# A change to a kernel

A Trainium2 kernel in raw Bass. Each change is traced through the code before it is run; then its result is given, and at the end why.

## The inputs

From the reference program:

~~~python
kernel_name = 'mk_macaron_d1_jaxref_r4_a1d12e'
_drawn_inputs = setup_inputs
def setup_inputs(seed: int=0):
    np.random.seed(seed)
    _w = jnp.asarray
    def _L0_attn_setup():
        import jax, jax.numpy as jnp
        import numpy as np
        D_MODEL = 512
        key = jax.random.key(seed)
        kx, kw, kb = jax.random.split(key, 3)
        B, T, D = (4, 1024, D_MODEL)
        x = jax.random.normal(kx, (B, T, D), dtype=jnp.float32)
        scale = 1.0 / np.sqrt(D)
        W = jax.random.uniform(kw, (D, 3 * D), dtype=jnp.float32, minval=-scale, maxval=scale)
        b = jax.random.uniform(kb, (3 * D,), dtype=jnp.float32, minval=-scale, maxval=scale)
        return {'x': x, 'W': W, 'b': b}
    _L0_attn_in = _L0_attn_setup()
    def _L0_ffn_setup():
        import jax, jax.numpy as jnp
        import numpy as np
        EPS = 1e-06
        Q_B = 128.0
        def layer_norm(x):
            mean = jnp.mean(x, axis=-1, keepdims=True)
            var = jnp.var(x, axis=-1, keepdims=True)
            return (x - mean) / jnp.sqrt(var + EPS)
        def absmax_quant(x):
            gamma = jnp.max(jnp.abs(x), axis=-1, keepdims=True)
            x_hat = jnp.clip(x * Q_B / gamma, -Q_B + EPS, Q_B - EPS)
            return x_hat * gamma / Q_B
        def ternarize_weights(w):
            gamma = jnp.mean(jnp.abs(w))
            return jnp.sign(jnp.round(w / (gamma + EPS))) * gamma
        def bitlinear(x, w):
            xn = layer_norm(x)
            x_hat = xn + jax.lax.stop_gradient(absmax_quant(xn) - xn)
            w_hat = w + jax.lax.stop_gradient(ternarize_weights(w) - w)
            return jnp.einsum('bsd,od->bso', x_hat, w_hat)
        key = jax.random.key(seed)
        k1, k2, k3 = jax.random.split(key, 3)
        B, S, D = (4, 512, 512)
        x = jax.random.normal(k1, (B, S, D), dtype=jnp.float32)
        w_fc = jax.random.normal(k2, (4 * D, D), dtype=jnp.float32) / np.sqrt(D)
        w_proj = jax.random.normal(k3, (D, 4 * D), dtype=jnp.float32) / np.sqrt(4 * D)
        return {'x': x, 'w_fc': w_fc, 'w_proj': w_proj}
    _L0_ffn_in = _L0_ffn_setup()
    _d = {'L0_attn_x': _L0_attn_in['x'], 'L0_attn_W': _L0_attn_in['W'], 'L0_attn_b': _L0_attn_in['b'], 'L0_ffn_w_fc': _L0_ffn_in['w_fc'], 'L0_ffn_w_proj': _L0_ffn_in['w_proj']}
    _x0 = _d['L0_attn_x']
    _d['L0_attn_x'] = jax.random.normal(jax.random.fold_in(jax.random.key(seed), 1), (2, 2048, 512), dtype=_x0.dtype)
    del _x0
    return _d
def setup_inputs(seed=0):
    import zlib
    import numpy as np
    out = dict(_drawn_inputs(seed))
    spreads = {}
    factors = {'L0_attn_b': 8.0}
    for name, (base, spread) in spreads.items():
        noise = np.random.default_rng([zlib.crc32(name.encode()), seed]).standard_normal(out[name].shape)
        drawn = base * np.exp(spread * noise) if base else spread * noise
        out[name] = jnp.asarray(drawn.astype(out[name].dtype))
    for name, factor in factors.items():
        out[name] = (out[name] * factor).astype(out[name].dtype)
    return out
~~~

## The kernel

This version passes the check below. Parts that the changes do not touch are left out, as marked.

~~~python
from contextlib import ExitStack
import concourse.bass as bass
from concourse import mybir
F32 = mybir.dt.float32
F16 = mybir.dt.float16
ALU = mybir.AluOpType
ACT = mybir.ActivationFunctionType
AX = mybir.AxisListType
P = 128
EPS_LN = 1e-5
EPS_BIT = 1e-6
XS = 2048.0
US = 1024.0
GS = 2.0 ** -5
TS = GS * US
def wait(eng, sem, value):
    if isinstance(value, int) and value <= 0:
        return
    eng.wait_ge(sem, value)
def macaron_kernel(nc, x, WT, W, b, wfT, wpT, out):
    NB, T, D = x.shape
    F = wfT.shape[1]
    DC = D // P
    FB = F // P
    SUB = 4
    TOK = SUB * P
    NT = NB * T // TOK
    TPB = T // TOK
    LAG = 4
    STEPS = FB
    NS = NT * SUB
# ... lines 32 to 38 left out
    with ExitStack() as ctx:
        def sb(name, shape, dt=F32):
            return ctx.enter_context(nc.sbuf_tensor(name, shape, dt))
        def sem(name):
            return ctx.enter_context(nc.semaphore(name))
        X = sb("X", [P, NS, D])
# ... lines 45 to 47 left out
        qT = sb("qT", [P, 2, 2, DC, P], F16)
        G2 = sb("G2", [P, LAG, 2, TOK], F16)
        U = sb("U", [P, 2, 2, DC, D], F16)
        Gacc = sb("Gacc", [P, DC, D])
# ... lines 52 to 61 left out
        scratch = sb("scratch", [P, 10240])
        def region(a, n, dt=F32):
            r = scratch[:, a:a + n]
            return r.bitcast(dt) if dt != F32 else r
        hl = region(0, 2048, F16).rearrange("p (h s d) -> p h s d", h=2, s=SUB)
        hlA = region(2048, 2048, F16).rearrange("p (h s d) -> p h s d", h=2, s=SUB)
        hlQ = region(4096, 2048, F16).rearrange("p (h s d) -> p h s d", h=2, s=SUB)
        gf = region(6144, 1024).rearrange("p (r t) -> p r t", r=2)
        sq = region(7168, 1024).rearrange("p (r t) -> p r t", r=2)
        vb = region(8192, 1024).rearrange("p (r t) -> p r t", r=2)
        ub = region(9216, 1024).rearrange("p (r t) -> p r t", r=2)
        sums = G2[:].rearrange("p a h t -> p (a h t)").bitcast(F32).rearrange("p (r t) -> p r t", r=4)
        Wst = [region(a, 1536).rearrange("p (j d) -> p j d", j=3) for a in (2048, 0)]
        GH = region(6144, 2048, F16).rearrange("p (h c d) -> p h c d", h=2, c=DC)
        term = [region(a, 512) for a in (3584, 1536, 9216)]
        wf_st = X[:, 4 * SUB:8 * SUB, :].rearrange("p (c s) d -> p c (s d)", c=DC)
        wp_st = [X[:, 2 * SUB:4 * SUB, :], region(2048, 4096).rearrange("p (c d) -> p c d", d=D)]
        WT_st = X[:, 4 * SUB:6 * SUB, :]
        W_st = X[:, 6 * SUB:8 * SUB, :].rearrange("p (c j) d -> p c j d", c=DC)
        def small(name, *shape):
            return sb(name, [P, *shape])
        st = small("st", SUB, 6)
# ... lines 84 to 96 left out
        mu = small("mu", DC)
        bcol = small("bcol", 12)
        acol, babs, ra, bn, raS = (small(n, 8) for n in ("acol", "babs", "ra", "bn", "raS"))
        red = small("red", 24)
# ... lines 101 to 103 left out
        def bank(name):
            return ctx.enter_context(nc.psum_tensor(name, [P, 512], F32))
        H = [bank("H0"), bank("H1")]
        A = [bank(f"A{s}") for s in range(SUB)]
        S = [bank("S0"), bank("S1")]
        QB = S + H
# ... lines 110 to 113 left out
        s_wst = [sem("Wchunk_loaded0"), sem("Wchunk_loaded1")]
# ... lines 115 to 122 left out
        ub_chain, ub_diag, ub_row, ub_prod, ub_hi, ub_lo = (
            sem(n) for n in ("u_chain", "u_diag", "u_row", "u_prod", "u_hi", "u_lo"))
        ln_stat, ln_aggr, ln_pre, ln_pow, ln_r, ln_v, ln_hi, ln_lo = (
            {k: sem(f"{n}{k}") for k in "FAQ"} for n in
            ("ln_stat", "ln_aggr", "ln_pre", "ln_pow", "ln_r", "ln_v", "ln_hi", "ln_lo"))
        ln_mean = {k: sem(f"ln_mean{k}") for k in "FA"}
        t_ready, t_saved = sem("t_ready"), sem("t_saved")
        h_ready, gelu_done, sq_done, hi_done, lo_done, acc_done, acc_one, proj_done = (
            sem(n) for n in ("h_ready", "gelu_done", "sq_done", "hi_done", "lo_done", "acc_done",
                             "acc_one", "proj_done"))
        stat_ready, post_step, post_pre, post_pow, p_sub, x_pre, x_sub = (
            sem(n) for n in ("stat_ready", "post_step", "post_pre", "post_pow", "p_sub", "x_pre", "x_sub"))
        gram_ready, gram_saved = sem("gram_ready"), sem("gram_saved")
        mu_saved = sem("mu_saved")
        qt_ready, qt_saved, q_ready, q_mul, q_add, q_saved = (
            sem(n) for n in ("qt_ready", "qt_saved", "q_ready", "q_mul", "q_add", "q_saved"))
        g_hi, g_lo, g_zero, gt_ready, gt_saved = (sem(n) for n in ("g_hi", "g_lo", "g_zero", "gt_ready", "gt_saved"))
        gu_ready, gu_saved, qd, red_ready, red_chain, s_pow, s_diag, s_row, s_saved = (
            sem(n) for n in ("gu_ready", "gu_saved", "quad_chain", "red_ready", "red_chain",
                             "s_pow", "s_diag", "s_row", "s_saved"))
        mw_ready = sem("mu_W_ready")
        qt, red_saved = sem("quad_term"), sem("red_saved")
        thr_p, sc_chain, sc_one = sem("thr_p"), sem("sc_chain"), sem("sc_one")
        POST = 9
        QN = 1 + 3 * (DC - 1)
        RC = 15
        block = ctx.enter_context(nc.Block())
        @block.sync
        def _(sp):
            sp.dma_start(X[:, 0:SUB, :], x_v[:, 0:SUB, :]).then_inc(s_x[0], 16)
            for c in range(DC):
                sp.dma_start(wf_st[:, c, :], wf_v[:, c, :]).then_inc(s_wf[c], 16)
            for c in range(4):
                sp.dma_start(wp_st[c // 2][:, 4 * (c % 2):4 * (c % 2) + 4, :],
                             wp_v[:, 4 * c:4 * c + 4, :]).then_inc(s_wp[c], 16)
            with nc.allow_non_contiguous_dma(reason="the bias, one element per partition"):
                sp.dma_start(bcol[:], b_v).then_inc(s_b, 16)
            sp.dma_start(X[:, SUB:2 * SUB, :], x_v[:, SUB:2 * SUB, :]).then_inc(s_x[1], 16)
            sp.wait_ge(tern_f, 4)
            sp.dma_start(WT_st, WT_v[:, 0:8, :]).then_inc(s_WT, 16)
            sp.dma_start(W_st, W_v[:, :, 0:2 * D].rearrange("p c (j d) -> p c j d", j=2)).then_inc(s_W, 16)
            sp.wait_ge(tern_p, 4)
            for t in (2, 3):
                sp.dma_start(X[:, t * SUB:(t + 1) * SUB, :],
                             x_v[:, t * SUB:(t + 1) * SUB, :]).then_inc(s_x[t], 16)
            sp.wait_ge(ub_prod, 8)
            for t in range(4, NT):
                sp.dma_start(X[:, t * SUB:(t + 1) * SUB, :],
                             x_v[:, t * SUB:(t + 1) * SUB, :]).then_inc(s_x[t], 16)
            for o in range(NB):
                for c in range(DC):
                    if c == 0:
                        sp.wait_ge(gram_ready, DC * TPB * (o + 1))
                    if c == 1:
                        sp.wait_ge(t_ready, SUB * (TPB * (o + 1) + 2))
                    if c >= 2:
                        sp.wait_ge(gu_saved, 2 * (DC * o + c - 1))
                        sp.wait_ge(mw_ready, DC * o + c - 1)
                    sp.dma_start(Wst[c % 2], W_v[:, DC - 1 - c, :].rearrange("p (j d) -> p j d", j=3)
                                 ).then_inc(s_wst[c % 2], 16)
            with sp.Fori(0, NT - 1) as m:
                sp.wait_ge(x_sub, SUB * (m + NT + 1))
                sp.dma_start(out_v[:, bass.ts(m, SUB), :], X[:, bass.ts(m, SUB), :]).then_inc(out_stored, 16)
            for s in range(SUB):
                r = (NT - 1) * SUB + s
                sp.wait_ge(x_sub, SUB * (2 * NT - 1) + s + 1)
                sp.dma_start(out_v[:, r, :], X[:, r, :]).then_inc(out_stored, 16)
            sp.wait_ge(out_stored, 16 * (NT - 1 + SUB))
        @block.gpsimd
        def _(pool):
            nc.gpsimd.memset(half[:], -0.5).then_inc(const_ready, 1)
            nc.gpsimd.memset(ones32[:], 1.0).then_inc(const_ready, 1)
            nc.gpsimd.memset(ones16[:], 1.0).then_inc(const_ready, 1)
            nc.gpsimd.memset(id32[:], 0.0).then_inc(const_ready, 1)
            nc.gpsimd.memset(id16[:], 0.0).then_inc(const_ready, 1)
            pool.wait_ge(const_ready, 5)
            for m in (id32, id16):
                nc.gpsimd.affine_select(out=m[:], in_=m[:], compare_op=ALU.not_equal, fill=1.0, base=0,
                                        pattern=[[-1, P]], channel_multiplier=1).then_inc(const_ready, 1)
            def rsqrt(dst, src, pre, done, k, per=1):
                pool.wait_ge(pre, per * (k + 1))
                nc.gpsimd.tensor_tensor(dst[:], src[:], half[:], ALU.pow).then_inc(done, 1)
            def tile(n, gram, nxt):
                if gram:
                    rsqrt(pwA, veA, ln_pre["A"], ln_pow["A"], n - 1)
                if nxt:
                    rsqrt(pw, ve, ln_pre["F"], ln_pow["F"], n + 1)
                rsqrt(pwP, veP, post_pre, post_pow, n)
            rsqrt(pw, ve, ln_pre["F"], ln_pow["F"], 0)
            tile(0, False, True)
            with pool.Fori(1, TPB + 1) as n:
                tile(n, True, True)
            rsqrt(ip, prod, red_chain, s_pow, 0, RC)
            with pool.Fori(TPB + 1, NT - 1) as n:
                tile(n, True, True)
            with pool.Fori(NT - 1, NT + 1) as n:
                tile(n, True, True)
            rsqrt(ip, prod, red_chain, s_pow, 1, RC)
            with pool.Fori(NT + 1, NT + 3) as n:
                tile(n, False, True)
            with pool.Fori(NT + 3, 2 * NT - 1) as n:
                tile(n, False, True)
            tile(2 * NT - 1, False, False)
        @block.tensor
        def _(pe):
            def transposes(i, k, src, sm_lo, dst_bank, done, chunk=0):
                ps = dst_bank[:].bitcast(F16).rearrange("p (h c t) -> p h c t", h=2, c=DC)
                pe.wait_ge(sm_lo, SUB * k + i + 1)
                for h in range(2):
                    for c in range(DC):
                        last = nc.tensor.transpose(ps[:, h, c, :], src[:, h, i, c * P:(c + 1) * P], id16[:])
                last.then_inc(done, 1)
            def fc(n, b):
                B = FB * n + b
                wait(pe, gelu_done, B - 1)
                for c in range(DC):
                    for h in range(2):
                        last = nc.tensor.matmul(H[b % 2][:], wf[:, c, b * P:(b + 1) * P], xT[:, h, c, :],
                                                start=(c == 0 and h == 0), stop=(c == DC - 1 and h == 1))
                last.then_inc(h_ready, 1)
            def proj(n, b):
                pe.wait_ge(lo_done, FB * n + b + 1)
                if b == 0:
                    wait(pe, x_sub, SUB * n)
                for s in range(SUB):
                    for h in range(2):
                        last = nc.tensor.matmul(A[s][:], G2[:, b % LAG, h, s * P:(s + 1) * P], wp[:, b, :],
                                                start=(b == 0 and h == 0), stop=(b == FB - 1 and h == 1))
                    if b == FB - 1:
                        last.then_inc(p_sub, 1)
                if b < FB - 1:
                    last.then_inc(proj_done, 1)
            def gram(n, m):
                if m == 0:
                    pe.wait_ge(ln_lo["A"], SUB * n)
                if m < 2 and n_has_q[0]:
                    pe.wait_ge(q_mul, SUB * (n - (NT - 1)) + 3 + m)
# ... lines 260 to 276 left out
            def q_transpose(n, s):
                m = n - (NT - 1)
                if s >= 2:
                    pe.wait_ge(q_mul, SUB * m + s - 1)
                transposes(s, m, hlQ, ln_lo["Q"], S[s % 2], qt_ready)
            def q_product(n, s):
                m = n - (NT - 1)
                pe.wait_ge(qt_saved, SUB * m + s + 1)
                for c in range(DC):
                    for i, (l, r) in enumerate(((0, 0), (0, 1), (1, 0))):
                        last = nc.tensor.matmul(S[s % 2][:], qT[:, s % 2, l, c, :], U[:, 0, r, c, :],
                                                start=(c == 0 and i == 0), stop=(c == DC - 1 and i == 2))
                last.then_inc(q_ready, 1)
            n_has_q = [False]
            def tile(n, with_gram, with_q, nxt, hooks=None):
                n_has_q[0] = with_q
                if with_q:
                    pe.wait_ge(post_step, POST * (n - 1) + 4)
                    q_transpose(n, 0)
                    pe.wait_ge(t_saved, SUB * n + 2)
                    q_transpose(n, 1)
                for b in range(LAG):
                    if b == 0:
                        pe.wait_ge(t_saved, SUB * (n + 1))
                    if hooks:
                        hooks(b)
                    fc(n, b)
                    if with_q and b in (1, 2):
                        q_product(n, b - 1)
                for b in range(LAG, STEPS):
                    if hooks:
                        hooks(b)
                    fc(n, b)
                    if hooks and (b - LAG) % 4 == 0:
                        pe.wait_ge(tern_p, (b - LAG) // 4 + 1)
                    proj(n, b - LAG)
                    if with_q:
                        if b in (5, 6):
                            q_transpose(n, b - 3)
                        if b in (7, 8):
                            q_product(n, b - 5)
                    if with_gram and 10 <= b < 14:
                        gram(n, b - 10)
                for i in range(SUB):
                    if hooks and i == 0:
                        pe.wait_ge(tern_p, 4)
                    if i == 3:
                        stats(n, nxt)
                    proj(n, FB - LAG + i)
                    if nxt and i < 2:
                        if i == 0:
                            if with_gram:
                                pe.wait_ge(gram_saved, DC * n)
                            if with_q:
                                pe.wait_ge(q_mul, SUB * (n - (NT - 2)))
                            if hooks:
                                pe.wait_ge(tsum_saved, 1)
                        else:
                            pe.wait_ge(gelu_done, FB * (n + 1))
                        for j in (2 * i, 2 * i + 1):
                            transposes(j, n + 1, hl, ln_lo["F"], QB[j], t_ready)
            def stats(n, nxt):
                pe.wait_ge(acc_done, FB * (n + 1))
                if nxt:
                    pe.wait_ge(t_saved, SUB * (n + 1) + 1)
                for j, a in enumerate((acc1, acc2)):
                    for s in range(SUB):
                        last = nc.tensor.matmul(S[0][:, SUB * j + s:SUB * j + s + 1], a[:, s * P:(s + 1) * P],
                                                ones32[:, 0:1], start=True, stop=True)
                last.then_inc(stat_ready, 1)
            def quad(o, n):
                pe.wait_ge(g_lo, DC * (o + 1))
                pe.wait_ge(t_saved, SUB * (n + 2))
                pe.wait_ge(post_step, POST * n + 4)
                for h in range(2):
                    ps = S[h][:].bitcast(F16)
                    k = 0
                    for i in range(DC - 1):
                        for j in range(i + 1, DC):
                            last = nc.tensor.transpose(ps[:, k * P:(k + 1) * P], GH[:, h, i, j * P:(j + 1) * P],
                                                       id16[:])
                            k += 1
                    last.then_inc(gt_ready, 1)
                for g in range(DC):
                    m = DC - 1 - g
                    if g == 1:
                        pe.wait_ge(gt_saved, 2 * (o + 1))
                    for j, r in ((1, 0), (0, 1)):
                        r += 2 if g % 2 == 0 else 0
                        if g >= 2:
                            pe.wait_ge(gu_saved, 2 * (DC * o + g - 2) + r % 2 + 1)
                        for c in reversed(range(DC)) if g else range(DC):
                            first_c = DC - 1 if g else 0
                            last_c = DC - 1 - first_c
                            for i, (l, h) in enumerate(((0, 0), (0, 1), (1, 0))):
                                last = nc.tensor.matmul(QB[r][:], GH[:, l, c, m * P:(m + 1) * P], U[:, j, h, c, :],
                                                        start=(c == first_c and i == 0),
                                                        stop=(c == last_c and i == 2))
                        last.then_inc(gu_ready, 1)
                    if g:
                        mu_w(o, g - 1, n)
                mu_w(o, DC - 1, n)
                pe.wait_ge(qd, QN * (o + 1))
                for r in range(3):
                    a = sums[:, r, :]
                    for c in range(DC):
                        last = nc.tensor.matmul(S[0][:, DC * r + c:DC * r + c + 1], a[:, c * P:(c + 1) * P],
                                                ones32[:, 0:1], start=True, stop=True)
                last.then_inc(red_ready, 1)
                pe.wait_ge(red_saved, 2 * (o + 1))
            def mu_w(o, g, n):
                m = DC - 1 - g
                if g == 0:
                    pe.wait_ge(x_sub, SUB * n + 1)
                pe.wait_ge(s_wst[g % 2], 16 * (2 * o + g // 2 + 1))
                for i, j in enumerate((1, 2, 0)):
                    for c in range(DC):
                        r = (g * 3 + i) * DC + c
                        last = nc.tensor.matmul(A[0][:, r:r + 1], Wst[g % 2][:, j, c * P:(c + 1) * P],
                                                mu[:, m:m + 1], start=True, stop=True)
                last.then_inc(mw_ready, 1)
            def rows(o, n):
                pe.wait_ge(t_saved, SUB * (n + 2))
                pe.wait_ge(post_step, POST * n + 4)
                for j in range(2):
                    pe.wait_ge(s_diag, 2 * o + j + 1)
                    for c in range(DC):
                        last = nc.tensor.matmul(S[j][:, c * P:(c + 1) * P], ones32[:], diag[:, j, c, :],
                                                start=True, stop=True)
                    last.then_inc(s_row, 1)
                pe.wait_ge(s_saved, 2 * (o + 1))
            pe.wait_ge(const_ready, 7)
            for i in range(SUB):
                transposes(i, 0, hl, ln_lo["F"], QB[i], t_ready)
            pe.wait_ge(abs_dve, 2)
            pe.wait_ge(abs_act, 2)
            nc.tensor.matmul(A[1][:, 0:4], ones32[:], absum[:, 0, :], start=True, stop=True
                             ).then_inc(total_ready, 1)
            def first(b):
# ... lines 416 to 454 left out
        def _(act):
            def ln_wait(kind, k, half, before=None):
                if half:
                    act.wait_ge(ln_lo[kind], SUB * k + 2)
                else:
                    if kind == "F":
                        act.wait_ge(ln_r["F"], 4 * (k + 1))
                    elif kind == "A":
                        act.wait_ge(ln_r["A"], 2 * (k + 1))
                    if before:
                        act.wait_ge(*before)
            def ln_rows(kind, k, t, dst, half):
                buf = ub if kind == "Q" else vb
                for s in (2 * half, 2 * half + 1):
                    if kind == "F":
                        nb, r = nbF[:, s:s + 1], rf[:, s:s + 1]
                    else:
                        nb, r = nbA[:, bass.ds(SUB * t + s, 1)], rA[:, bass.ds(SUB * t + s, 1)]
                    nc.scalar.activation(buf[:, s % 2, :], X[:, SUB * t + s, :], ACT.Identity, bias=nb, scale=r
                                         ).then_inc(ln_v[kind], 1)
                for s in (2 * half, 2 * half + 1):
                    act.wait_ge(ln_v[kind], SUB * k + s + 1)
                    nc.scalar.activation(dst[:, 0, s, :], buf[:, s % 2, :], ACT.Copy).then_inc(ln_hi[kind], 1)
            def save_transposed(i, k, dst, ready, done):
                act.wait_ge(ready, SUB * k + i + 1)
                nc.scalar.activation(dst, QB[i][:].bitcast(F16).rearrange("p (h c t) -> p h c t", h=2, c=DC),
                                     ACT.Copy).then_inc(done, 1)
            def save_q(m, s):
                act.wait_ge(qt_ready, SUB * m + s + 1)
                if s >= 2:
                    act.wait_ge(q_ready, SUB * m + s - 1)
                nc.scalar.activation(qT[:, s % 2], S[s % 2][:].bitcast(F16).rearrange(
                    "p (h c t) -> p h c t", h=2, c=DC), ACT.Copy).then_inc(qt_saved, 1)
            def gelu(n, b):
                B = FB * n + b
                act.wait_ge(h_ready, B + 1)
                wait(act, acc_done, B - 1)
                nc.scalar.activation(gf[:, b % 2, :], H[b % 2][:], ACT.Gelu, scale=hscale[:, 0:1]
                                     ).then_inc(gelu_done, 1)
            def split(n, b, rows):
                B = FB * n + b
# ... lines 496 to 507 left out
            def tile(n, with_gram, with_q, nxt, hooks=None, next_q=True):
                m = n - (NT - 1)
                t = n + 1 - NT if with_q else n + 1
                for b in range(STEPS + 1):
                    if with_q and b == 0:
                        save_q(m, 0)
                        save_q(m, 1)
                    if b < STEPS:
                        gelu(n, b)
                    rows = []
                    if with_q and next_q and b in (10, 12):
                        rows = ["Q", m + 1, m + 1, hlQ, (b - 10) // 2, (q_saved, SUB * (m + 1))]
                    if with_gram and b in (4, 6):
                        rows = ["A", n - 1, n - 1, hlA, (b - 4) // 2, (ln_lo["F"], SUB * (n + 1))]
                    if nxt and b in (11, 13):
                        rows = ["F", n + 1, t, hl, (b - 11) // 2,
                                (ln_lo["A"], SUB * n) if with_gram else (ln_lo["F"], SUB * (n + 1))]
                    if b:
                        split(n, b - 1, rows)
                    if rows:
                        ln_rows(*rows[:-1])
                    if hooks:
                        hooks(b)
                    if with_q:
                        if b in (6, 7):
                            save_q(m, b - 4)
                if nxt:
                    for i in range(SUB):
                        if i == 0:
                            act.wait_ge(h_ready, FB * (n + 1))
                        save_transposed(i, n + 1, xT[:, :, :, i * P:(i + 1) * P], t_ready, t_saved)
# ... lines 539 to 557 left out
            def first(b):
                if 9 <= b < 13:
                    for i in (2 * (b - 9), 2 * (b - 9) + 1):
                        act.wait_ge(ub_prod, i + 1)
                        nc.scalar.activation(U[:, i // 4, 0, i % 4, :], ub[:, i % 2, :], ACT.Copy
                                             ).then_inc(ub_hi, 1)
            act.wait_ge(s_x[1], 16)
            tile(0, False, False, True, first)
            for t in range(2, NT):
                act.wait_ge(s_x[t], 16)
            with act.Fori(1, TPB + 1) as n:
                tile(n, True, False, True)
            def quad(o):
                act.wait_ge(gt_ready, 2 * o + 1)
                k = 0
                for i in range(DC - 1):
                    w = DC - 1 - i
                    last = nc.scalar.activation(
                        GH[:, 0, i + 1:DC, i * P:(i + 1) * P],
                        S[0][:].bitcast(F16)[:, k * P:(k + w) * P].rearrange("p (c d) -> p c d", c=w), ACT.Copy)
                    k += w
                last.then_inc(gt_saved, 1)
            quad(0)
            with act.Fori(TPB + 1, NT - 1) as n:
                tile(n, True, False, True)
            for j in range(2):
                ln_wait("Q", 0, j)
                ln_rows("Q", 0, 0, hlQ, j)
            with act.Fori(NT - 1, NT + 1) as n:
                tile(n, True, True, True)
            quad(1)
            with act.Fori(NT + 1, NT + 3) as n:
                tile(n, False, True, True)
# ... lines 591 to 595 left out
        def _(dve):
            V = nc.vector
            def ln_stats(kind, k, s, row):
                V.bn_stats((st if kind == "F" else stA)[:, s, :], X[:, row, :]).then_inc(ln_stat[kind], 1)
            def ln_var(kind, k, t):
                stats = st if kind == "F" else stA
# ... lines 602 to 615 left out
                    V.tensor_scalar(veA[:], vtot[:], 1.0 / D, EPS_LN, ALU.mult, ALU.add).then_inc(ln_pre["A"], 1)
# ... lines 617 to 623 left out
                    V.tensor_scalar(rA[:, bass.ts(t, SUB)], pwA[:], XS, None, ALU.mult).then_inc(ln_r["A"], 1)
# ... lines 625 to 630 left out
                    V.tensor_tensor(zz[:], rz[:], vtot[:], ALU.mult).then_inc(ln_r["F"], 1)
                    dve.wait_ge(ln_r["F"], 4 * k + 2)
                    dve.wait_ge(ln_pow["F"], k + 1)
                    V.scalar_tensor_tensor(rf[:], pw[:], XS, zz[:], ALU.mult, ALU.mult).then_inc(ln_r["F"], 1)
                    dve.wait_ge(ln_r["F"], 4 * k + 3)
                    dve.wait_ge(ln_mean["F"], k + 1)
                    V.scalar_tensor_tensor(nbF[:], mF[:], -1.0, rf[:], ALU.mult, ALU.mult).then_inc(ln_r["F"], 1)
            def ln_low(kind, k, s, dst):
                buf = ub if kind == "Q" else vb
                dve.wait_ge(ln_hi[kind], SUB * k + s + 1)
                dve.wait_ge(ln_v[kind], SUB * k + s + 1)
                V.tensor_tensor(dst[:, 1, s, :], buf[:, s % 2, :], dst[:, 0, s, :], ALU.subtract
                                ).then_inc(ln_lo[kind], 1)
            def ln_lows(kind, k, half, dst):
                ln_low(kind, k, 2 * half, dst)
                ln_low(kind, k, 2 * half + 1, dst)
            def hidden(n, b):
                B = FB * n + b
# ... lines 649 to 693 left out
            def post_product(n, t, pair):
                for s in (2 * pair, 2 * pair + 1):
                    row = SUB * t + s
                    dve.wait_ge(x_pre, SUB * n + s + 1)
                    dve.wait_ge(p_sub, SUB * n + s + 1)
                    V.scalar_tensor_tensor(X[:, row, :], A[s][:], cP[:, s:s + 1], X[:, row, :],
                                           ALU.mult, ALU.add).then_inc(x_sub, 1)
            def gram_add(n, m):
                dve.wait_ge(gram_ready, DC * (n - 1) + m + 1)
                w = D - m * P
                if m == DC - 1:
                    V.scalar_tensor_tensor(mu[:], S[m % 2][:, 256:256 + DC], TS / XS, mu[:],
                                           ALU.mult, ALU.add).then_inc(mu_saved, 1)
                V.scalar_tensor_tensor(Gacc[:, m, m * P:D], S[m % 2][:, 0:w], GS / XS / XS, Gacc[:, m, m * P:D],
                                       ALU.mult, ALU.add).then_inc(gram_saved, 1)
            def q_add_rows(n, s):
                m = n - (NT - 1)
                row = SUB * m + s
                k = SUB * m + s
                dve.wait_ge(q_ready, k + 1)
                if s >= 2:
                    dve.wait_ge(q_saved, k - 1)
                V.tensor_tensor(ub[:, s % 2, :], S[s % 2][:], Srow[:], ALU.mult).then_inc(q_mul, 1)
                V.tensor_tensor(X[:, row, :], X[:, row, :], Brow[:], ALU.add).then_inc(q_add, 1)
                dve.wait_ge(q_mul, k + 1)
                dve.wait_ge(q_add, k + 1)
                V.tensor_tensor(X[:, row, :], X[:, row, :], ub[:, s % 2, :], ALU.add).then_inc(q_saved, 1)
            def tile(n, with_gram, with_q, nxt, hooks=None, next_q=True, post=True):
                m = n - (NT - 1)
                t = n + 1 - NT if with_q else n + 1
                t_last = n - 1 if with_gram else n - 1 - NT
                if post:
                    post_rows(n - 1, t_last)
                for b in range(STEPS):
                    if with_gram and b < 2:
                        dve.wait_ge(x_sub, SUB * (n - 1) + 2 * (b + 1))
                    if with_q and b in (5, 9):
                        dve.wait_ge(q_saved, SUB * m + (2 if b == 5 else 4))
                    if nxt and b == 10:
                        ln_scale("F", n + 1, t)
                    hidden(n, b)
                    if post and b == 0:
                        post_product(n - 1, t_last, 1)
                    if hooks:
                        hooks(b)
                    if with_q:
                        if next_q and b in (10, 12):
                            ln_lows("Q", m + 1, (b - 10) // 2, hlQ)
                        if b in (2, 3, 7, 8):
                            q_add_rows(n, (2, 3, 7, 8).index(b))
                    if with_gram:
                        if b < 2:
                            for s in (2 * b, 2 * b + 1):
                                ln_stats("A", n - 1, s, SUB * (n - 1) + s)
                        if b == 1:
                            ln_var("A", n - 1, n - 1)
                        if b == 2:
                            ln_scale("A", n - 1, n - 1)
                        if b in (4, 6):
                            ln_lows("A", n - 1, (b - 4) // 2, hlA)
                        if 10 <= b < 14:
                            gram_add(n, b - 10)
                    if nxt:
                        s01, s23 = (5, 9) if with_q else (7, 8)
                        if b in (s01, s23):
                            for s in ((0, 1) if b == s01 else (2, 3)):
                                ln_stats("F", n + 1, s, SUB * t + s)
                        if b == s23:
                            ln_var("F", n + 1, t)
                        if b in (11, 13):
                            ln_lows("F", n + 1, (b - 11) // 2, hl)
                post_scalars(n)
            V.memset(Gacc[:], 0.0).then_inc(g_zero, 1)
            V.memset(mu[:], 0.0).then_inc(g_zero, 1)
            dve.wait_ge(s_x[0], 16)
            for s in range(SUB):
# ... lines 770 to 778 left out
            def thresholds(j, total):
                dve.wait_ge(total_ready, j + 1)
                V.tensor_reduce(gam[:, j:j + 1], total, AX.X, ALU.add).then_inc(scal, 1)
                dve.wait_ge(scal, 1 if j == 0 else 7)
                V.tensor_scalar(gam[:, j:j + 1], gam[:, j:j + 1], 1.0 / (D * F), None, ALU.mult).then_inc(scal, 1)
                dve.wait_ge(scal, 2 if j == 0 else 8)
                V.tensor_scalar(theta[:, j, 0:1], gam[:, j:j + 1], EPS_BIT, 0.5, ALU.add, ALU.mult
                                ).then_inc(neg_ready, 1)
                V.tensor_scalar(theta[:, j, 1:2], gam[:, j:j + 1], EPS_BIT, -0.5, ALU.add, ALU.mult
                                ).then_inc(neg_ready, 1)
                dve.wait_ge(neg_ready, 2 * (j + 1))
            def ternary(j, i, src, dst, below, done):
                V.tensor_scalar(below, src, theta[:, j, 1:2], None, ALU.is_lt).then_inc(done[0], 1)
                dve.wait_ge(done[0], i + 1)
                V.scalar_tensor_tensor(dst, src, theta[:, j, 0:1], below, ALU.is_gt, ALU.subtract
                                       ).then_inc(done[1], 1)
# ... lines 795 to 816 left out
            def first(b):
                if b == 0:
                    dve.wait_ge(total_ready, 2)
                    V.tensor_reduce(gam[:, 1:2], A[0][:, 0:4], AX.X, ALU.add).then_inc(scal, 1)
                    dve.wait_ge(scal, 7)
                    V.tensor_scalar(gam[:, 1:2], gam[:, 1:2], 1.0 / (D * F), None, ALU.mult).then_inc(scal, 1)
# ... lines 823 to 870 left out
            def first_all(b):
                first_low(b)
                first(b)
                if b == 12:
                    dve.wait_ge(tsum_ready, 1)
                    V.tensor_copy(Tsum[:], S[1][:]).then_inc(tsum_saved, 1)
            def first_low(b):
                if 8 <= b < 12:
                    for i in (2 * (b - 8), 2 * (b - 8) + 1):
                        dve.wait_ge(ub_hi, i + 1)
                        V.tensor_tensor(U[:, i // 4, 1, i % 4, :], ub[:, i % 2, :], U[:, i // 4, 0, i % 4, :],
                                        ALU.subtract).then_inc(ub_lo, 1)
            dve.wait_ge(s_x[1], 16)
            tile(0, False, False, True, first_all, post=False)
            for t in range(2, NT):
                dve.wait_ge(s_x[t], 16)
            dve.wait_ge(g_zero, 2)
            dve.wait_ge(tsum_saved, 1)
            with dve.Fori(1, TPB + 1) as n:
                tile(n, True, False, True)
            def quad(o, n):
                dve.wait_ge(gram_saved, DC * TPB * (o + 1))
                for m in range(DC):
                    V.tensor_copy(GH[:, 0, m, m * P:D], Gacc[:, m, m * P:D]).then_inc(g_hi, 1)
                for m in range(DC):
                    dve.wait_ge(g_hi, DC * o + m + 1)
                    V.tensor_tensor(GH[:, 1, m, m * P:D], Gacc[:, m, m * P:D], GH[:, 0, m, m * P:D],
                                    ALU.subtract).then_inc(g_lo, 1)
                dve.wait_ge(gt_ready, 2 * (o + 1))
                k = 0
                for i in range(DC - 1):
                    w = DC - 1 - i
                    last = V.tensor_copy(GH[:, 1, i + 1:DC, i * P:(i + 1) * P],
                                         S[1][:].bitcast(F16)[:, k * P:(k + w) * P].rearrange("p (c d) -> p c d", c=w))
                    k += w
                last.then_inc(gt_saved, 1)
                post_rows(n, n % NT)
                post_product(n, n % NT, 1)
                for g in range(DC):
                    m = DC - 1 - g
                    r = 2 if g % 2 == 0 else 0
                    dve.wait_ge(s_wst[g % 2], 16 * (2 * o + g // 2 + 1))
                    wq_, wk_, wv_ = (Wst[g % 2][:, j, :] for j in range(3))
                    dve.wait_ge(gu_ready, 2 * (DC * o + g) + 1)
                    if g == 0:
                        V.tensor_tensor(sums[:, 0, :], QB[r][:], wk_, ALU.mult).then_inc(qd, 1)
                        V.tensor_tensor(sums[:, 1, :], QB[r][:], wv_, ALU.mult).then_inc(gu_saved, 1)
                        dve.wait_ge(gu_ready, 2 * (DC * o + g) + 2)
                        V.tensor_tensor(sums[:, 2, :], QB[r + 1][:], wq_, ALU.mult).then_inc(gu_saved, 1)
                    else:
                        dve.wait_ge(qd, QN * o + 3 * g - 2)
                        V.tensor_tensor(term[0], QB[r][:], wk_, ALU.mult).then_inc(qt, 1)
                        V.tensor_tensor(term[1], QB[r][:], wv_, ALU.mult).then_inc(gu_saved, 1)
                        dve.wait_ge(qt, (DC - 1) * o + g)
                        V.tensor_tensor(sums[:, 0, :], sums[:, 0, :], term[0], ALU.add).then_inc(qd, 1)
                        dve.wait_ge(gu_ready, 2 * (DC * o + g) + 2)
                        V.tensor_tensor(term[2], QB[r + 1][:], wq_, ALU.mult).then_inc(gu_saved, 1)
                        dve.wait_ge(gu_saved, 2 * (DC * o + g) + 1)
                        V.tensor_tensor(sums[:, 1, :], sums[:, 1, :], term[1], ALU.add).then_inc(qd, 1)
                        dve.wait_ge(gu_saved, 2 * (DC * o + g) + 2)
                        V.tensor_tensor(sums[:, 2, :], sums[:, 2, :], term[2], ALU.add).then_inc(qd, 1)
                dve.wait_ge(red_ready, o + 1)
                V.tensor_copy(red[:, 0:3 * DC], S[0][:, 0:3 * DC]).then_inc(red_saved, 1)
                V.tensor_reduce(red[:, 3 * DC:6 * DC].rearrange("p (r a) -> p r a", a=1),
                                A[0][:, 0:3 * DC * DC].rearrange("p (g r) -> p r g", g=DC), AX.X, ALU.add
                                ).then_inc(red_saved, 1)
                V.memset(Gacc[:], 0.0).then_inc(g_zero, 1)
                V.memset(mu[:], 0.0).then_inc(g_zero, 1)
                dve.wait_ge(g_zero, 2 * (o + 2))
            def quad_scale(o):
                def chain(ins):
                    c0[0] += 1
                    ins.then_inc(red_chain, 1)
                    dve.wait_ge(red_chain, c0[0])
                def chain_v(ins):
                    c1[0] += 1
                    ins.then_inc(sc_chain, 1)
                    dve.wait_ge(sc_chain, c1[0])
                c0, c1 = [RC * o], [5 * o]
                dve.wait_ge(red_saved, 2 * (o + 1))
                kk_, kv_, qq_, mk, mv, mq = (red[:, DC * i:DC * (i + 1)] for i in range(6))
                bq, bk, bv = (bcol[:, DC * i:DC * (i + 1)] for i in range(3))
                n_q, n_k = bn[:, 0:DC], bn[:, DC:2 * DC]
                r_q, r_k = ra[:, 0:DC], ra[:, DC:2 * DC]
                chain(V.tensor_tensor(mk, mk, r_k, ALU.mult))
                chain(V.scalar_tensor_tensor(k1[:], n_k, float(T * TS), mk, ALU.mult, ALU.add))
                chain(V.tensor_tensor(mq, mq, r_q, ALU.mult))
                chain(V.scalar_tensor_tensor(q1[:], n_q, float(T * TS), mq, ALU.mult, ALU.add))
                chain(V.tensor_tensor(kk[:], bk, mk, ALU.mult))
                chain(V.tensor_tensor(kk[:], kk[:], kk_, ALU.add))
                chain(V.tensor_tensor(qq[:], bq, mq, ALU.mult))
                chain(V.tensor_tensor(qq[:], qq[:], qq_, ALU.add))
                chain(V.tensor_tensor(k2[:], bk, k1[:], ALU.mult))
                chain(V.tensor_tensor(kk[:], kk[:], k2[:], ALU.add))
                chain(V.tensor_tensor(q2[:], bq, q1[:], ALU.mult))
                chain(V.tensor_tensor(qq[:], qq[:], q2[:], ALU.add))
                chain(V.tensor_tensor(kk[:], kk[:], r_k, ALU.mult))
                chain(V.tensor_tensor(qq[:], qq[:], r_q, ALU.mult))
                chain(V.tensor_tensor(prod[:], kk[:], qq[:], ALU.mult))
                chain_v(V.tensor_tensor(kv[:], bv, k1[:], ALU.mult))
                chain_v(V.tensor_tensor(kv[:], kv[:], kv_, ALU.add))
                chain_v(V.tensor_tensor(k2[:], n_k, mv, ALU.mult))
                chain_v(V.tensor_tensor(kv[:], kv[:], k2[:], ALU.add))
                dve.wait_ge(s_pow, o + 1)
                chain_v(V.tensor_tensor(sc2[:], kv[:], ip[:], ALU.mult))
                V.tensor_scalar(scol[:], sc2[:], 1.0 / (XS * US), None, ALU.mult).then_inc(sc_one, 1)
                V.tensor_tensor(bsc[:], sc2[:], n_q, ALU.mult).then_inc(sc_one, 1)
                dve.wait_ge(sc_one, 2 * (o + 1))
                for j, col in ((0, scol), (1, bsc)):
                    for c in range(DC):
                        last = V.tensor_scalar(diag[:, j, c, :], id32[:], col[:, c:c + 1], None, ALU.mult)
                    last.then_inc(s_diag, 1)
            def quad_rows(o):
                for j, row in ((0, Srow), (1, Brow)):
                    dve.wait_ge(s_row, 2 * o + j + 1)
                    V.tensor_copy(row[:], S[j][:]).then_inc(s_saved, 1)
                dve.wait_ge(s_saved, 2 * (o + 1))
# ... lines 988 to 1008 left out
def kernel(L0_attn_x, L0_attn_W, L0_attn_b, L0_ffn_w_fc, L0_ffn_w_proj):
# ... lines 1010 to 1021 left out
    args = [nc.dram_tensor(n, a.shape, F32, kind="ExternalInput").ap() for n, a in arrays.items()]
    out = nc.dram_tensor("out", arrays["x"].shape, F32, kind="ExternalOutput").ap()
# ... lines 1024 to 1026 left out
~~~

## The check

Each version is built for the chip and then run in the instruction-level simulator with its race detector on. The run must end, and the outputs must be finite and agree with the reference within bounds. A version can fail by a data race, a semaphore race, a deadlock, NaN or inf, wrong values, a read of memory that it has not written, or a refusal by the build. The simulator fills memory that was never written with NaN and refuses most reads of bytes that still belong to an earlier tile. The race detector takes semaphore waits and drains, with what follows from them, as order. Queue order serves between TensorE's matmuls and transposes, except in the row-tile case below; on another engine it does not order a compute instruction's write after an earlier compute instruction's read, whatever the distance. It also counts as data races, when nothing orders them, two engines on one PSUM bank and 32-partition quadrant, reads included; two matmuls from different row tiles of one tiling mode into one bank and quadrant; and two Pool instructions in which different Q7 cores both read or both write the same 16 partitions, the cores being counted from each operand's start partition. A wait on an engine's compute instruction covers its earlier compute instructions. Most reads of SBUF or PSUM bytes last written under another tensor's name are refused, padding included.

## Change 1, to the kernel above

~~~diff
--- before.py
+++ after.py
@@ -71,6 +71,10 @@
         vb = region(8192, 1024).rearrange("p (r t) -> p r t", r=2)
         ub = region(9216, 1024).rearrange("p (r t) -> p r t", r=2)
         sums = G2[:].rearrange("p a h t -> p (a h t)").bitcast(F32).rearrange("p (r t) -> p r t", r=4)
+        more = region(8192, 1024).rearrange("p (r t) -> p r t", r=2)
+        mu_sum = [sums[:, 3, :], more[:, 0, :], more[:, 1, :]]
+        qT32 = qT[:].rearrange("p a h c t -> p (a h c t)").bitcast(F32)
+        mu_term = [qT32[:, 0:512], qT32[:, 512:1024], region(9728, 512)]
         Wst = [region(a, 1536).rearrange("p (j d) -> p j d", j=3) for a in (2048, 0)]
         GH = region(6144, 2048, F16).rearrange("p (h c d) -> p h c d", h=2, c=DC)
         term = [region(a, 512) for a in (3584, 1536, 9216)]
@@ -140,7 +144,7 @@
         gu_ready, gu_saved, qd, red_ready, red_chain, s_pow, s_diag, s_row, s_saved = (
             sem(n) for n in ("gu_ready", "gu_saved", "quad_chain", "red_ready", "red_chain",
                              "s_pow", "s_diag", "s_row", "s_saved"))
-        mw_ready = sem("mu_W_ready")
+        mw_prod, mw_ready = sem("mu_W_product"), sem("mu_W_sum")
         qt, red_saved = sem("quad_term"), sem("red_saved")
         thr_p, sc_chain, sc_one = sem("thr_p"), sem("sc_chain"), sem("sc_one")
         POST = 9
@@ -177,7 +181,7 @@
                         sp.wait_ge(t_ready, SUB * (TPB * (o + 1) + 2))
                     if c >= 2:
                         sp.wait_ge(gu_saved, 2 * (DC * o + c - 1))
-                        sp.wait_ge(mw_ready, DC * o + c - 1)
+                        sp.wait_ge(mw_prod, 3 * (DC * o + c - 1))
                     sp.dma_start(Wst[c % 2], W_v[:, DC - 1 - c, :].rearrange("p (j d) -> p j d", j=3)
                                  ).then_inc(s_wst[c % 2], 16)
             with sp.Fori(0, NT - 1) as m:
@@ -208,15 +212,24 @@
                 if nxt:
                     rsqrt(pw, ve, ln_pre["F"], ln_pow["F"], n + 1)
                 rsqrt(pwP, veP, post_pre, post_pow, n)
+            def quad(o):
+                for g in range(1, DC):
+                    for i in range(3):
+                        pool.wait_ge(mw_prod, 3 * (DC * o + g) + i + 1)
+                        if g > 1:
+                            pool.wait_ge(mw_ready, 3 * ((DC - 1) * o + g - 2) + i + 1)
+                        nc.gpsimd.tensor_tensor(mu_sum[i], mu_sum[i], mu_term[i], ALU.add).then_inc(mw_ready, 1)
             rsqrt(pw, ve, ln_pre["F"], ln_pow["F"], 0)
             tile(0, False, True)
             with pool.Fori(1, TPB + 1) as n:
                 tile(n, True, True)
+            quad(0)
             rsqrt(ip, prod, red_chain, s_pow, 0, RC)
             with pool.Fori(TPB + 1, NT - 1) as n:
                 tile(n, True, True)
             with pool.Fori(NT - 1, NT + 1) as n:
                 tile(n, True, True)
+            quad(1)
             rsqrt(ip, prod, red_chain, s_pow, 1, RC)
             with pool.Fori(NT + 1, NT + 3) as n:
                 tile(n, False, True)
@@ -373,28 +386,18 @@
                                                         start=(c == first_c and i == 0),
                                                         stop=(c == last_c and i == 2))
                         last.then_inc(gu_ready, 1)
-                    if g:
-                        mu_w(o, g - 1, n)
-                mu_w(o, DC - 1, n)
-                pe.wait_ge(qd, QN * (o + 1))
-                for r in range(3):
-                    a = sums[:, r, :]
+                for r in (3, 4, 5, 0, 1, 2):
+                    if r == 3:
+                        pe.wait_ge(gu_saved, 2 * (DC * o + 2) + 2)
+                        pe.wait_ge(mw_ready, 3 * (DC - 1) * (o + 1))
+                    if r == 0:
+                        pe.wait_ge(qd, QN * (o + 1))
+                    a = sums[:, r, :] if r < 4 else more[:, r - 4, :]
                     for c in range(DC):
-                        last = nc.tensor.matmul(S[0][:, DC * r + c:DC * r + c + 1], a[:, c * P:(c + 1) * P],
+                        last = nc.tensor.matmul(H[0][:, DC * r + c:DC * r + c + 1], a[:, c * P:(c + 1) * P],
                                                 ones32[:, 0:1], start=True, stop=True)
                 last.then_inc(red_ready, 1)
-                pe.wait_ge(red_saved, 2 * (o + 1))
-            def mu_w(o, g, n):
-                m = DC - 1 - g
-                if g == 0:
-                    pe.wait_ge(x_sub, SUB * n + 1)
-                pe.wait_ge(s_wst[g % 2], 16 * (2 * o + g // 2 + 1))
-                for i, j in enumerate((1, 2, 0)):
-                    for c in range(DC):
-                        r = (g * 3 + i) * DC + c
-                        last = nc.tensor.matmul(A[0][:, r:r + 1], Wst[g % 2][:, j, c * P:(c + 1) * P],
-                                                mu[:, m:m + 1], start=True, stop=True)
-                last.then_inc(mw_ready, 1)
+                pe.wait_ge(red_saved, o + 1)
             def rows(o, n):
                 pe.wait_ge(t_saved, SUB * (n + 2))
                 pe.wait_ge(post_step, POST * n + 4)
@@ -577,6 +580,17 @@
                         S[0][:].bitcast(F16)[:, k * P:(k + w) * P].rearrange("p (c d) -> p c d", c=w), ACT.Copy)
                     k += w
                 last.then_inc(gt_saved, 1)
+                for g in range(DC):
+                    m = DC - 1 - g
+                    if g == 0:
+                        act.wait_ge(mu_saved, TPB * (o + 1))
+                        act.wait_ge(ln_lo["F"], SUB * (TPB * (o + 1) + 2))
+                    act.wait_ge(s_wst[g % 2], 16 * (2 * o + g // 2 + 1))
+                    for i, j in enumerate((1, 2, 0)):
+                        if g > 1:
+                            act.wait_ge(mw_ready, 3 * ((DC - 1) * o + g - 2) + i + 1)
+                        nc.scalar.activation((mu_sum if g == 0 else mu_term)[i], Wst[g % 2][:, j, :], ACT.Copy,
+                                             scale=mu[:, m:m + 1]).then_inc(mw_prod, 1)
             quad(0)
             with act.Fori(TPB + 1, NT - 1) as n:
                 tile(n, True, False, True)
@@ -929,14 +943,12 @@
                         V.tensor_tensor(sums[:, 1, :], sums[:, 1, :], term[1], ALU.add).then_inc(qd, 1)
                         dve.wait_ge(gu_saved, 2 * (DC * o + g) + 2)
                         V.tensor_tensor(sums[:, 2, :], sums[:, 2, :], term[2], ALU.add).then_inc(qd, 1)
+                dve.wait_ge(mw_ready, 3 * (DC - 1) * (o + 1))
+                V.memset(mu[:], 0.0).then_inc(g_zero, 1)
+                V.memset(Gacc[:], 0.0).then_inc(g_zero, 1)
+                dve.wait_ge(g_zero, 2 * (o + 2))
                 dve.wait_ge(red_ready, o + 1)
-                V.tensor_copy(red[:, 0:3 * DC], S[0][:, 0:3 * DC]).then_inc(red_saved, 1)
-                V.tensor_reduce(red[:, 3 * DC:6 * DC].rearrange("p (r a) -> p r a", a=1),
-                                A[0][:, 0:3 * DC * DC].rearrange("p (g r) -> p r g", g=DC), AX.X, ALU.add
-                                ).then_inc(red_saved, 1)
-                V.memset(Gacc[:], 0.0).then_inc(g_zero, 1)
-                V.memset(mu[:], 0.0).then_inc(g_zero, 1)
-                dve.wait_ge(g_zero, 2 * (o + 2))
+                V.tensor_copy(red[:], H[0][:, 0:6 * DC]).then_inc(red_saved, 1)
             def quad_scale(o):
                 def chain(ins):
                     c0[0] += 1
@@ -947,7 +959,7 @@
                     ins.then_inc(sc_chain, 1)
                     dve.wait_ge(sc_chain, c1[0])
                 c0, c1 = [RC * o], [5 * o]
-                dve.wait_ge(red_saved, 2 * (o + 1))
+                dve.wait_ge(red_saved, o + 1)
                 kk_, kv_, qq_, mk, mv, mq = (red[:, DC * i:DC * (i + 1)] for i in range(6))
                 bq, bk, bv = (bcol[:, DC * i:DC * (i + 1)] for i in range(3))
                 n_q, n_k = bn[:, 0:DC], bn[:, DC:2 * DC]
~~~

### Trace

Step 1, the hunks. Constants: x is (2, 2048, 512), so NT=8, TPB=4, DC=4, FB=16, SUB=4.
- Views: `more` (scratch 8192..9215, the `vb` bytes), `mu_sum` = G2 row 3 plus `more`, `mu_term` = two halves of qT plus scratch 9728..10239 (row 1 of `ub`).
- Semaphores: `mw_prod` is new; `mw_ready` moves from PE to Pool.
- SP: the chunk reload waits for `mw_prod` instead of `mw_ready`.
- Pool: `quad(o)` adds `mu_term` into `mu_sum`, g=1..3.
- PE: `mu_w` is removed with its waits on `x_sub` and `s_wst`; six column sums go into H[0] instead of three into S[0]; `red_saved` target becomes o+1.
- ACT: twelve scaled copies of Wst per quad.
- DVE: memsets move before `red_ready`; one copy H[0][:,0:24] to `red`; A[0] is no longer read.
- `quad_scale`: `red_saved` target o+1.

Step 2, shapes. qT is [P,2,2,4,128] F16, 2048 halves, 1024 fp32, so `qT32[:, 512:1024]` ends exactly at the end. Scratch 9728+512 = 10240 fits. G2 is 4·2·512 halves = 2048 fp32, so `sums[:, 3, :]` is slot 3. `term[2]` is 9216..9727, disjoint from `mu_term[2]`. GH ends at 8191, and Wst and `term[0..1]` lie below 4096. hlQ (4096..6143), live across quad(1), is untouched.

Step 3, arithmetic. The old matmul summed W[p,j,d]·mu[p,m] over p, then over g. The new path scales by `scale=mu[:, m:m+1]`, adds over g, and sums partitions against ones. The j order (1,2,0) is k, v, q; rows r=3,4,5 go to columns 12..23, where `quad_scale` takes mk, mv, mq at i=3,4,5. `red` has 24 columns. Values agree up to fp32 rounding.

Step 4, ACT's first writes, g=0. Is G2 slot 3 free? Its last reader is `proj(n, 15)`. ACT has waited `gt_ready, 2 * o + 1`, which PE raises in its quad behind that matmul; the proj waited `lo_done`, covering DVE's low write. Is `vb` free? ACT waits `ln_lo["F"], SUB * (TPB*(o+1)+2)`: 24 and 40. F normalisations k=0..5 are done by tile 4 (24) and k=0..9 by tile 8 (40). The A rows at b=4,6 precede the F rows at b=11,13. ACT's own reads of `vb` are covered because `ln_low` waits for `ln_hi`. So `vb` is free.

Step 5, `mu_term` first writes, g=1. `ub` row 1 in quad(1): Q rows for m+1 at b=10,12 have their lows on DVE at b=10,12, and `q_add_rows` runs at b=2,3,7,8; all precede the F low at b=13 on DVE, so the value 40 covers them. In quad(0) the earlier users are the U splits in tile 0, equally covered. qT in quad(1): its last PE read is `q_product(8, 3)` at b=8, before PE's `gt_ready`. In quad(0) qT has not been used; ACT writes it before Pool reads.

Step 6, ACT against Pool. Pool at g waits `mw_prod, 3*(4o+g)+i+1`: for o=0, g=1 it is 4,5,6, exactly the g=1 products, and it covers the g=0 sums. At g=2, `mw_ready` ≥ 1,2,3 orders each add after its predecessor on the same row; at g=3, 4,5,6. For o=1, g=2: 3*3+i+1 = 10,11,12, the adds of g=1. ACT's waits before overwriting `mu_term[i]` use the same numbers. Each semaphore has one incrementing engine. All Pool operands start at partition 0 in SBUF, so each Q7 core keeps to its own partitions; the Trainium skill's GPSIMD page warns that program order does not make one Pool instruction wait for another, and these explicit waits provide it.

Step 7, Wst reload. SP for c=2 needs `mw_prod` 3 and `gu_saved` 2 (o=0): ACT's g=0 and DVE's three reads are complete. c=3 needs 6 and 4; at o=1, c=2 needs 15 = 12+3 and 10. PE no longer reads Wst, so dropping its counter loses no reader. ACT's `s_wst` targets 16 and 32 per parity, then 48 and 64, match the loads.

Step 8, `mu`. Is it complete before ACT reads? `mu_saved` counts one per gram tile, n=1..4 and 5..8, so 4 and 8 are right. DVE clears it after `mw_ready` 9(o+1); the last adds waited `mw_prod` 12(o+1), covering every ACT read. The Gacc memset follows DVE's own reads in the hi/lo split, and DVE order does not order that write. It is closed by PE's `g_lo` wait, then `gt_ready`, which DVE waited for.

Step 9, H[0]. For odd g the products use S0,S1; for even g H0,H1. Before the new sums PE waits `gu_saved, 2 * (DC * o + 2) + 2`, i.e. 6 or 14: DVE's g=2 reads of H0 and H1 are done. Meanwhile DVE reads only S0,S1 for g=3. r=0..2 wait for `qd`, 10 per quad, as DVE raises 1+9. DVE reads H[0] after `red_ready`, and PE cannot start the next `fc` into H[0] before `red_saved` o+1. Each single-column matmul has start=True; the PSUM page says this clears bits, not data, so earlier columns survive.

Step 10, removed waits. `x_sub, SUB*n+1` guarded A[0] from `mu_w`; with A[0] unused, proj's own `x_sub` wait remains. DVE's A[0] read is gone too. Are the S banks safe for later users? `qd` covers DVE's g=3 reads.

Step 11, reuse afterwards. G2 slot 3, `vb`, `ub` and qT are rewritten in later tiles or between them by ACT or DVE. PE waited for `mw_ready` and read the sums before its next `fc`, and ACT enters through `h_ready` or `qt_ready`, DVE through `red_ready`. PE's call sites are partly left out, but ACT's and DVE's queues place quad between tiles 4/5 and 8/9.

Step 12, a cycle? Pool's quad follows `rsqrt(pwP, veP, post_pre, post_pow, n)`, whose DVE producer is in `post_scalars` or `post_rows` (bodies left out), both before DVE's g loop. ACT's g=0,1 need no Pool; g=2 needs Pool's g=1 adds and SP's c=2 load, which needs ACT's and DVE's g=0 only. DVE's wait for `mw_ready` comes after all its g=3 work. The chain runs forward with no loop. Whether `post_rows` touches scratch is not shown.

Step 13, legality. ACT reads SBUF fp32 with a [P,1] scale pointer, which the ScalarE page allows; Copy with pointer scale is not in the printed parts of the kernel before the change (Identity used pointers before), and nothing printed forbids it. Pool touches no PSUM.

Step 14, weighing. No fault was found. The riskiest access is ACT's write over `ub` row 1 and qT in quad(1), closed by `act.wait_ge(ln_lo["F"], ...)` and `gt_ready`. A builder objection to the pointer scale on Copy is the remaining doubt. The forecast is a pass.

Verdict before the run: it passes the check (chance of passing: 86 in 100).

### Result

The version passed the check.

## Why change 1 passed

A near version failed with a data race:

~~~text
PsumBankConflict: PSUM bank conflict (core 0): PE WRITE(S0) and the earlier DVE READ(S0) both use PSUM bank 6, partitions 0-31, and nothing orders them: the earlier instruction is DVE instruction #626 and engine PE is only synchronized with DVE instructions through #616.
Prior Instruction I-7121 : DVE TensorTensor out=[dt.float32@scratch_set+1536:[[10240, 128], [1, 512]]] in=[dt.float32@S0_set:[[512, 128], [1, 512]], dt.float32@scratch_set+1024:[[10240, 128], [1, 512]]] op=AluOpType.mult  update:S[gu_saved]++1
[cut]
~~~

From that version to this one:

~~~diff
--- before.py
+++ after.py
@@ -389,4 +389,5 @@
                 for r in (3, 4, 5, 0, 1, 2):
                     if r == 3:
+                        pe.wait_ge(gu_saved, 2 * (DC * o + 2) + 2)
                         pe.wait_ge(mw_ready, 3 * (DC - 1) * (o + 1))
                     if r == 0:
@@ -394,5 +395,5 @@
                     a = sums[:, r, :] if r < 4 else more[:, r - 4, :]
                     for c in range(DC):
-                        last = nc.tensor.matmul(S[0][:, DC * r + c:DC * r + c + 1], a[:, c * P:(c + 1) * P],
+                        last = nc.tensor.matmul(H[0][:, DC * r + c:DC * r + c + 1], a[:, c * P:(c + 1) * P],
                                                 ones32[:, 0:1], start=True, stop=True)
                 last.then_inc(red_ready, 1)
@@ -948,5 +949,5 @@
                 dve.wait_ge(g_zero, 2 * (o + 2))
                 dve.wait_ge(red_ready, o + 1)
-                V.tensor_copy(red[:], S[0][:, 0:6 * DC]).then_inc(red_saved, 1)
+                V.tensor_copy(red[:], H[0][:, 0:6 * DC]).then_inc(red_saved, 1)
             def quad_scale(o):
                 def chain(ins):
~~~

The place where it could most easily have broken is the PSUM bank that takes the six column sums, because PE can now write three of them while DVE is still in its last trip. For odd g, `r = 2 if g % 2 == 0 else 0` gives `QB[0]`, which is S0, and for even g it gives H0.

The near version wrote the first three sums into `S[0]` with no new wait but the one for `mw_ready`; only the other three waited for `qd`. That counter follows ACT's products and Pool's adds and says nothing of DVE's PSUM reads at g=3. The message names a DVE multiply of S0 by `scratch_set+1024` (`Wst[1]`, j=2) into `scratch_set+1536` (`term[1]`), updating `gu_saved`. This is `V.tensor_tensor(term[1], QB[r][:], wv_, ALU.mult)` for an odd g. It is g=3, since PE's waits before the g=3 products already cover g=1.

This version writes `H[0]`, last read by DVE at g=2, behind `pe.wait_ge(gu_saved, 2 * (DC * o + 2) + 2)`, which is 6 or 14. Counts 5 and 6 are the g=2 increments, so both H0 reads are over, while g=3 touches only S0 and S1.

The kernel before the change wrote its sums into `S[0]` only after the wait for `qd`, which follows all g=3 reads. The deciding rule, two engines unordered on one bank and quadrant, comes from the message; the Trainium skill's PSUM page agrees.

On a chip. No chip run of this version is shown, and a pass in the simulator leaves that open.

The trace in hindsight. The forecast was right. Step 9 decided it: it places g=2 in H0 and H1 and g=3 in S0 and S1, recounts the wait as 6 or 14, and ties the reads to it. Step 14 named ACT's writes over `ub` row 1 and qT as the riskiest access, whereas the near version broke at the bank of step 9; both places are closed by printed lines. The result settles step 13's doubt about a [P,1] scale pointer on Copy, as far as build and simulator go. Steps 11 and 12 leaned on left-out lines: the call sites of `quad` on PE and also on DVE, whose place in the queue step 11 states as if it were printed, and the bodies of `post_rows` and `post_scalars`.

To carry over. When a change lets a matmul start earlier by waiting on a different counter, list the last reads of its PSUM bank on the other engines and check that the new wait covers them; a counter of SBUF sums does not cover PSUM reads that another engine makes and that nothing before the increment has waited for.
